# A change to a kernel

A Trainium2 kernel in raw Bass. Each change is traced through the code before it is run; then its result is given, and at the end why.

## The inputs

From the reference program:

~~~python
kernel_name = 'mk_gnn_preln_d2_gnn_r8_4f386d'
_drawn_inputs = setup_inputs
def setup_inputs(seed: int=0):
    np.random.seed(seed)
    _w = jnp.asarray
    def _rec_inputs():
        import jax
        import jax.numpy as jnp
        _gk = jax.random.key(seed)
        x = -0.0005121 + 1.001 * jax.random.normal(jax.random.fold_in(_gk, 1), (12500, 32), jnp.float32)
        src = jax.random.randint(jax.random.fold_in(_gk, 2), (400000,), 0, 12500, jnp.int32)
        dst = jax.random.randint(jax.random.fold_in(_gk, 3), (400000,), 0, 12500, jnp.int32)
        _o = jnp.argsort(dst, stable=True)
        src = src[_o]
        dst = dst[_o]
        edge_attr_32 = -9.77346e-05 + 0.999888 * jax.random.normal(jax.random.fold_in(_gk, 12), (400000, 32), jnp.float32)
        node_vec1 = jax.random.uniform(jax.random.fold_in(_gk, 13), (12500, 1), jnp.float32, 0.0, 0.999991)
        node_vec1_n2 = jax.random.uniform(jax.random.fold_in(_gk, 14), (12500, 1), jnp.float32, 0.0, 0.999991)
        return (x, src, dst, edge_attr_32, node_vec1, node_vec1_n2)
    x, src, dst, edge_attr_32, node_vec1, node_vec1_n2 = _rec_inputs()
    def _L0_gnn_setup():
        import jax, jax.numpy as jnp
        import numpy as np
        N_NODES = 12500
        N_EDGES = 200000
        D_FEAT = 32
        key = jax.random.key(seed)
        k1, k2, k3, k4, k5 = jax.random.split(key, 5)
        src_feats = jax.random.normal(k1, (N_NODES, D_FEAT), dtype=jnp.float32)
        cj = jax.random.uniform(k2, (N_NODES, 1), dtype=jnp.float32)
        ci = jax.random.uniform(k3, (N_NODES, 1), dtype=jnp.float32)
        src_idx = jax.random.randint(k4, (N_EDGES,), 0, N_NODES, dtype=jnp.int32)
        dst_idx = jax.random.randint(k5, (N_EDGES,), 0, N_NODES, dtype=jnp.int32)
        return {'src_feats': src_feats, 'cj': cj, 'ci': ci, 'src_idx': src_idx, 'dst_idx': dst_idx}
    _L0_gnn_all = _L0_gnn_setup()
    _L0_gnn_in = {k: v for k, v in _L0_gnn_all.items() if k in ()}
    del _L0_gnn_all
    def _L1_gnn_setup():
        import jax, jax.numpy as jnp
        import numpy as np
        N_NODES = 6250
        N_EDGES = 200000
        D_FEAT = 32
        key = jax.random.key(seed)
        k1, k2, k3, k4 = jax.random.split(key, 4)
        node_feat = jax.random.normal(k1, (N_NODES, D_FEAT), dtype=jnp.float32)
        edge_feat = jax.random.normal(k2, (N_EDGES, D_FEAT), dtype=jnp.float32)
        eps = jnp.zeros((1,), dtype=jnp.float32)
        src = jax.random.randint(k3, (N_EDGES,), 0, N_NODES, dtype=jnp.int64)
        dst = jax.random.randint(k4, (N_EDGES,), 0, N_NODES, dtype=jnp.int64)
        return {'node_feat': node_feat, 'edge_feat': edge_feat, 'eps': eps, 'src': src, 'dst': dst}
    _L1_gnn_all = _L1_gnn_setup()
    _L1_gnn_in = {k: v for k, v in _L1_gnn_all.items() if k in ('eps',)}
    del _L1_gnn_all
    return {'x': x, 'src': src, 'dst': dst, 'edge_attr_32': edge_attr_32, 'node_vec1': node_vec1, 'node_vec1_n2': node_vec1_n2, 'L1_gnn_eps': _L1_gnn_in['eps']}
def setup_inputs(seed=0):
    import zlib
    import numpy as np
    out = dict(_drawn_inputs(seed))
    spreads = {}
    factors = {}
    for name, (base, spread) in spreads.items():
        noise = np.random.default_rng([zlib.crc32(name.encode()), seed]).standard_normal(out[name].shape)
        drawn = base * np.exp(spread * noise) if base else spread * noise
        out[name] = jnp.asarray(drawn.astype(out[name].dtype))
    for name, factor in factors.items():
        out[name] = (out[name] * factor).astype(out[name].dtype)
    return out
~~~

## The kernel

This version passes the check below. Parts that the changes do not touch are left out, as marked.

~~~python
import concourse.bass as bass
from concourse import mybir
from contextlib import ExitStack
F32 = mybir.dt.float32
I32 = mybir.dt.int32
F16 = mybir.dt.float16
BF16 = mybir.dt.bfloat16
ALU = mybir.AluOpType
ACT = mybir.ActivationFunctionType
AX = mybir.AxisListType.X
LN_EPS = 1e-5
def gnn_two_layers(nc, x, src, dst, edge_attr, node_vec1, node_vec1_n2, eps, out):
    N, F = x.shape
    E = src.shape[0]
    P = 128
    J = 25
    UNITS = E // (P * J)
    SORTED = 3
    BATCHES = -(-UNITS // SORTED)
    LAST = UNITS - (BATCHES - 1) * SORTED
    PADDED = BATCHES * SORTED
    assert E == UNITS * P * J and UNITS <= P and BATCHES % 2 == 0
    ROUNDS = (BATCHES - 6) // 2
    SE = SORTED * J
    NP = 125
    C = N // NP
    CHUNKS = 4
    CC = C // CHUNKS
    assert N == NP * C and C == CHUNKS * CC
    BUCKETS = C // 2
    TILES = 2 * BUCKETS
    CAP = 2 * P
    SLOTS = TILES * P
    GROUP = 10
    HALF = GROUP // 2
    GROUPS = TILES // GROUP
    assert TILES == GROUPS * GROUP and GROUPS % 2 == 0 and GROUP % 2 == 0
    S = 3
    WIDE = S * F
    WS = 128
    WA = 320
    WT = 224
    UP = WA - WT
    Q = P // F
    QN = (P // Q) * C
    KQ = QN // WS
    assert Q * QN >= N and QN == KQ * WS
    ACC = QN + WA
    FARS = Q * KQ
    ROW = F + 1
    LAYERS = 2
    HELPED = CHUNKS - 1
    TO_INTEGER = 1.5 * 2.0 ** 23
    PAD = 10
    assert TILES % PAD == 0
    MESSAGES = 4
# ... lines 57 to 64 left out
    table0 = nc.dram_tensor("table0", (N, WIDE), BF16, kind="Internal").ap()
    table1 = nc.dram_tensor("table1", (N, F), F32, kind="Internal").ap()
    table0_v = table0.rearrange("(p c) f -> p c f", c=C)
    table1_v = table1.rearrange("(p c) f -> p c f", c=C)
    records = nc.dram_tensor("records", (BATCHES * SLOTS + 2 * SE * P, ROW), F32, kind="Internal").ap()
    records_b = records[0:BATCHES * SLOTS, :].rearrange("(b p t) w -> b p (t w)", p=P, t=TILES)
    ctx = ExitStack()
    with ctx:
        def sb(name, shape, dt=F32):
            return ctx.enter_context(nc.sbuf_tensor(name, shape, dt))
        def pb(name, shape, dt=F32):
            return ctx.enter_context(nc.psum_tensor(name, shape, dt))
        def sem(name):
            return ctx.enter_context(nc.semaphore(name))
        ident = sb("ident", [P, P])
        ident16 = sb("ident16", [P, P], F16)
        before = sb("before", [P, P], F16)
# ... lines 82 to 111 left out
        parts = sb("parts", [NP, C, WIDE], BF16)
# ... lines 113 to 135 left out
        second = sb("second", [P, SE])
        unhandled = sb("unhandled", [P, SE])
        outside = sb("outside", [P, SE])
        tile_rel = sb("tile_rel", [P, SE])
# ... lines 140 to 157 left out
        GE = GROUP * P
        SIZES = [2 * 2 * GE, 2 * GROUP * WA, MESSAGES * GROUP * WIDE, 2 * GE]
# ... lines 160 to 163 left out
        def dst_onehot(g, t):
            room = dst_room[:, g % 2, 0:WA] if t == 0 else dst_room[:, g % 2, WA + (t - 1) * WT:WA + t * WT]
            return room if g == 0 and t == 0 else room[:, 0:WT]
        sorted_message = arena[:, starts[2]:starts[2] + SIZES[2]].rearrange("p (k t w) -> p k t w", k=MESSAGES, t=GROUP)
        key_row = arena[0:NP, starts[3]:starts[3] + SIZES[3]].bitcast(F16).rearrange("p (k e) -> p k e", k=2)
        PIECE = CC * F
# ... lines 170 to 182 left out
        BANK = 512
# ... lines 184 to 190 left out
        far_spread = misc[:, WS:2 * WS]
        prefix = misc[:, 2 * WS:2 * WS + SORTED * BUCKETS]
        base_ps = candidates[1][:, 0:UNITS]
        most_ps = misc[0:1, 2 * WS:2 * WS + P]
        def per_layer(name):
            return [sem(f"{name}{l}") for l in range(LAYERS)]
        def per_half(name):
            return [sem(f"{name}_{h}") for h in range(2)]
        def per_layer_half(name):
            return [[sem(f"{name}{l}_{h}") for h in range(2)] for l in range(LAYERS)]
        x_loaded = [sem(f"x_loaded{k}") for k in range(CHUNKS)]
        small_loaded = sem("small_loaded")
# ... lines 203 to 208 left out
        record_loaded = per_layer_half("record_loaded")
        table_stored = per_layer("table_stored")
        scatters_begun = sem("scatters_begun")
        gathers_begun = sem("gathers_begun")
# ... lines 213 to 241 left out
        table_ready = sem("table_ready")
        part1_ready = sem("part1_ready")
        parts_ready = sem("parts_ready")
# ... lines 245 to 282 left out
        def chunk(k):
            return slice(k * CC, (k + 1) * CC)
        def per_node(t, k):
            return t[:, chunk(k)].unsqueeze(2).to_broadcast([NP, CC, F])
        def center(eng, k):
            return eng.tensor_tensor(centered[:, chunk(k), :], xs[:, chunk(k), :], per_node(mean, k), ALU.subtract)
        def add_product(eng, k):
            return eng.tensor_tensor(xs[:, chunk(k), :], xs[:, chunk(k), :], product[k], ALU.add)
        def is_first(b):
            return isinstance(b, int) and b == 0
        def left_after(b):
            return BATCHES - 1 - b if isinstance(b, int) else 2
        def over_batches(eng, body):
            for b in range(2):
                body(b, b, 1)
            with eng.Fori(0, ROUNDS) as r:
                body(r * 2 + 2, 0, r + 2)
                body(r * 2 + 3, 1, r + 2)
            for b in range(2 + 2 * ROUNDS, BATCHES):
                body(b, b % 2, b // 2 + 1)
        def ahead(l, b, h, u, g):
            if 0 <= g < GROUPS:
                return b, h, u, g
            if g >= GROUPS and l == 1 and left_after(b) > 0:
                return b + 1, 1 - h, u + h, g - GROUPS
            return None
        def over_groups(l, b, step):
            for g in range(-3 if l == 0 else -6 if is_first(b) else 0, GROUPS):
                step(g)
        def at_least(eng, semaphore, value):
            if not isinstance(value, int) or value > 0:
                eng.wait_ge(semaphore, value)
        def any_beyond(eng):
            eng.wait_ge(flag_ready, 1)
            return eng.value_load(any_far_i[0:1, 0:1], min_val=0, max_val=1)
        def is_last(b):
            return left_after(b) == 0
        def units_in(b):
            return LAST if is_last(b) else SORTED
        def all_units(b, u):
            return SORTED * (u - 1) + units_in(b)
        def batch_units(b):
            return bass.ds(b * SORTED, units_in(b))
        @block.sync
        def _(sp):
            def sp_at_least(semaphore, value):
                if not isinstance(value, int) or value > 0:
                    sp.wait_ge(semaphore, value)
                    sp.sem_inc(loads_begun, 1)
            def load_src_sorted(b, h):
                n = units_in(b)
                sp.dma_start(src_sorted[:, h, 0:n * J].rearrange("p (v j) -> p v j", j=J),
                             src_v[batch_units(b), :, :].rearrange("v p j -> p v j")).then_inc(src_sorted_loaded[h], 16)
            def load_stage(b, h):
                for v in range(units_in(b)):
                    sp.dma_start(stage[:, h, v * J:(v + 1) * J, 0:F],
                                 attr_v[bass.ds(b * SORTED + v, 1), :, :].rearrange("o p (j f) -> (o p) j f", f=F)).then_inc(stage_loaded[h], 16)
            def fill(b, h):
                sp.dma_start(records_b[bass.ds(b, 1), :, :].rearrange("o p (k n) -> (o p) k n", k=TILES // PAD),
                             pad[:].rearrange("p t w -> p (t w)").unsqueeze(1).to_broadcast([P, TILES // PAD, PAD * ROW])).then_inc(padded[h], 16)
            def load_record(l, b, h):
                sp.dma_start(record[:, h, :, :].rearrange("p t w -> p (t w)"),
                             records_b[bass.ds(b, 1), :, :].rearrange("o p n -> (o p) n")).then_inc(record_loaded[l][h], 16)
            load_src_sorted(0, 0)
            sp.dma_start(dst_first[:], dst.rearrange("(s n) -> s n", n=P * J)[:, 0:2]).then_inc(first_loaded, 16)
            sp.dma_start(dst_all[:, 0:SORTED, :], dst_pv[:, 0:SORTED, :]).then_inc(dst0_loaded, 16)
            load_stage(0, 0)
            sp_at_least(pad_ready, 2)
# ... lines 351 to 355 left out
            sp.dma_start(eps_in[:], eps.partition_broadcast(NP)).then_inc(small_loaded, 16)
            sp.dma_start(dst_all[:, SORTED:UNITS, :], dst_pv[:, SORTED:UNITS, :]).then_inc(dst_loaded, 16)
            load_src_sorted(1, 1)
            load_stage(1, 1)
            fill(1, 1)
            def step0(b, h, u):
                left = left_after(b)
                if left >= 2:
                    sp_at_least(scans_ready, b + 1)
                    load_src_sorted(b + 2, h)
                sp_at_least(scattered[h], 16 * J * all_units(b, u))
                sp_at_least(key_rows_ready[0], 2 * GROUPS * (b - 1))
                sp_at_least(dst_onehot_ready[0], GROUPS * (b - 1))
                load_record(0, b, h)
                if left >= 2:
                    load_stage(b + 2, h)
                    fill(b + 2, h)
            over_batches(sp, step0)
            def load_far(l, s):
                sp.dma_start(src_far[:], src_v[bass.ds(s, 1), :, :].rearrange("o p j -> (o p) j")).then_inc(far_loaded[l], 16)
                sp.dma_start(dst_far[:], dst_v[bass.ds(s, 1), :, :].rearrange("o p j -> (o p) j")).then_inc(far_loaded[l], 16)
                if l == 1:
                    sp.dma_start(attr.rearrange("p j f -> p (j f)"),
                                 attr_v[bass.ds(s, 1), :, :].rearrange("o p n -> (o p) n")).then_inc(far_loaded[l], 16)
            def far_loads(l):
                with sp.If(any_beyond(sp) > 0):
                    with sp.Fori(0, UNITS) as s:
                        sp_at_least(far_added[l], s * FARS + 1)
                        load_far(l, s)
                    sp_at_least(far_added[l], UNITS * FARS + 1)
# ... lines 386 to 392 left out
            def step1(b, h, u):
                left = left_after(b)
                if left >= 2:
                    sp_at_least(key_rows_ready[1], 2 * GROUPS * (b + 1))
                    sp_at_least(dst_onehot_ready[1], GROUPS * (b + 1))
                    sp_at_least(sum_ready, GROUPS * (b + 1))
                    load_record(1, b + 2, h)
# ... lines 400 to 402 left out
        def _(pool):
            pool.memset(zero[:], 0.0).then_inc(ln_eps_ready, 1)
            pool.memset(ln_eps[:], LN_EPS).then_inc(ln_eps_ready, 1)
            pool.memset(ident[:], 0.0).then_inc(pool_steps, 1)
            pool.memset(before[:], 0.5).then_inc(pool_steps, 1)
            pool.iota(bucket_iota[:], pattern=[[1, BUCKETS], [0, J]], base=0, channel_multiplier=0,
                      allow_small_or_imprecise_dtypes=True).then_inc(consts_ready, 1)
            pool.memset(not_first[:], 1.0).then_inc(pool_steps, 1)
            pool.wait_ge(pool_steps, 3)
            pool.affine_select(out=ident[:], in_=ident[:], compare_op=ALU.not_equal, fill=1.0, base=0,
                               pattern=[[-1, P]], channel_multiplier=1).then_inc(ident_ready, 1)
            pool.memset(not_first[:, :, 0:1], 0.0).then_inc(consts_ready, 1)
            pool.affine_select(out=before[:], in_=before[:], compare_op=ALU.is_ge, fill=-0.5, base=-1,
                               pattern=[[1, P]], channel_multiplier=-1).then_inc(consts_ready, 1)
            pool.memset(halves[:], 0.5).then_inc(consts_ready, 1)
            pool.memset(less_halves[:], -0.5).then_inc(consts_ready, 1)
            pool.iota(batch_start[:], pattern=[[SLOTS, BATCHES]], base=-TILES, channel_multiplier=0,
                      allow_small_or_imprecise_dtypes=True).then_inc(consts_ready, 1)
            pool.iota(trash[:], pattern=[[SE * P, 2], [P, SE]], base=BATCHES * SLOTS, channel_multiplier=1,
                      allow_small_or_imprecise_dtypes=True).then_inc(consts_ready, 1)
            pool.iota(window_iota[:], pattern=[[1, WA]], base=0, channel_multiplier=0,
                      allow_small_or_imprecise_dtypes=True).then_inc(consts_ready, 1)
            pool.iota(row_key[:], pattern=[[P, 2]], base=0, channel_multiplier=1,
                      allow_small_or_imprecise_dtypes=True).then_inc(consts_ready, 1)
            pool.iota(far_start[:], pattern=[[WS, FARS]], base=0, channel_multiplier=0,
                      allow_small_or_imprecise_dtypes=True).then_inc(consts_ready, 1)
            def scatter(b, h, u):
                pool.wait_ge(ranked, b + 1)
                pool.wait_ge(stage_loaded[h], 16 * all_units(b, u))
                pool.wait_ge(padded[h], 16 * u)
                pool.sem_inc(scatters_begun, 1)
                for e in range(units_in(b) * J):
                    pool.indirect_dma_start(
                        records, bass.IndirectOffsetOnAxis(ap=place_i[:, h, e:e + 1], axis=0),
                        stage[:, h, e, :], None).then_inc(scattered[h], 16)
            over_batches(pool, scatter)
            def far_gathers(l):
                with pool.If(any_beyond(pool) > 0):
                    pool.wait_ge(table_stored[l], 16 * CHUNKS)
                    with pool.Fori(0, UNITS) as s:
                        pool.wait_ge(far_loaded[l], (32 if l == 0 else 48) * (s + 1))
                        pool.sem_inc(gathers_begun, 1)
                        for j in range(J):
                            pool.indirect_dma_start(
                                message[:, j, :] if l == 0 else rows[:, j, :], None, table0 if l == 0 else table1,
                                bass.IndirectOffsetOnAxis(ap=src_far[:, j:j + 1], axis=0)).then_inc(far_gathered[l], 16)
            far_gathers(0)
            for k in range(HELPED):
                pool.wait_ge(product_ready, k + 1)
                add_product(pool, k).then_inc(x1_ready, 1)
                pool.wait_ge(mean_ready, k + 1)
                center(pool, k).then_inc(centered_ready, 1)
            far_gathers(1)
        @block.scalar
        def _(act):
            act.wait_ge(ln_eps_ready, 2)
            nc.scalar.activation(root_eps[:], ln_eps[:], ACT.Sqrt)
            def square(l, k):
                if l == 0 or k < HELPED:
                    act.wait_ge(centered_ready, l * CHUNKS + k + 1)
                else:
                    act.wait_ge(last_centered, 1)
                nc.scalar.activation(squares[k], centered[:, chunk(k), :], ACT.Square).then_inc(squares_ready, 1)
            def deviation(l, k):
                act.wait_ge(var_ready, l * CHUNKS + k + 1)
                nc.scalar.activation(std[:, chunk(k)], sumsq[:, chunk(k)], ACT.Sqrt, bias=ln_eps[0:NP, 0:1],
                                     scale=1.0 / F).then_inc(std_ready, 1)
            def table_part1(l, k):
                act.wait_ge(table_ready, l * CHUNKS + k + 1)
                nc.scalar.activation(parts[:, chunk(k), 0:F], centered[:, chunk(k), :], ACT.Copy).then_inc(part1_ready, 1)
            def store_table(l, k):
                if l == 0:
                    act.wait_ge(parts_ready, k + 1)
                    act.dma_start(table0_v[:, chunk(k), :], parts[:, chunk(k), :]).then_inc(table_stored[0], 16)
                else:
                    act.wait_ge(table_ready, CHUNKS + k + 1)
                    act.dma_start(table1_v[:, chunk(k), :], centered[:, chunk(k), :]).then_inc(table_stored[1], 16)
            def copy_prefix(b):
                act.wait_ge(prefix_ready, b + 1)
                nc.scalar.activation(prefix16[:, 0:units_in(b) * BUCKETS], prefix[:, 0:units_in(b) * BUCKETS], ACT.Copy).then_inc(prefix_copied, 1)
            def clear_acc(l):
                if l == 0:
                    act.wait_ge(keys_built, 2)
                else:
                    act.wait_ge(nodes_ready, CHUNKS)
                nc.scalar.activation(acc[:], zero[:, 0:1].to_broadcast([P, ACC]), ACT.Copy).then_inc(acc_zeroed, 1)
            for l in range(LAYERS):
                def node_rows():
                    for i in range(CHUNKS + 3):
                        if 0 <= i - 2 < CHUNKS:
                            deviation(l, i - 2)
                        if i < CHUNKS:
                            square(l, i)
                        if 0 <= i - 3 < CHUNKS:
                            if l == 1:
                                store_table(l, i - 3)
                            table_part1(l, i - 3)
# ... lines 500 to 502 left out
                def copy_keys(b, h, u, g):
                    nth = GROUPS * b + g
                    for k in range(2):
                        act.wait_ge(key_rows_ready[l], 2 * nth + k + 1)
                        if k == 0:
                            at_least(act, src_onehot_ready[l], 2 * nth - 2)
                        nc.scalar.activation(key_row[:, g % 2, k * HALF * P:(k + 1) * HALF * P],
                                             key_rows[k][0:NP, 0:HALF * P], ACT.Copy).then_inc(key_rows_copied[l], 1)
                def copy_candidates(b, h, u, g):
                    nth = GROUPS * b + g
                    at_least(act, sorted_done[l], nth - 3)
                    for k in range(2):
                        act.wait_ge(candidates_ready[l], 2 * nth + k + 1)
                        nc.scalar.activation(
                            sorted_message[:, (2 * h + g) % MESSAGES, k * HALF:(k + 1) * HALF, :],
                            candidates[k][:, 0:HALF * WIDE].rearrange("p (t w) -> p t w", t=HALF), ACT.Copy).then_inc(message_ready[l], 1)
                def first_part(b, h, u, g):
                    nth = GROUPS * b + g
                    at_least(act, sorted_done[l], nth - 3)
                    act.wait_ge(sum_ready, nth + 1)
                    nc.scalar.activation(sorted_message[:, (2 * h + g) % MESSAGES, :, 0:F], summed[:, (2 * h + g) % MESSAGES, :, :],
                                         ACT.Relu).then_inc(first_ready, 1)
                def second_part(b, h, u, g):
                    act.wait_ge(left_ready, GROUPS * b + g + 1)
                    nc.scalar.activation(sorted_message[:, (2 * h + g) % MESSAGES, :, F:2 * F], summed[:, (2 * h + g) % MESSAGES, :, :],
                                         ACT.Copy).then_inc(second_ready, 1)
                def copy_sorted(b, h):
                    act.wait_ge(sorted_done[l], GROUPS * (b + 1))
                    at_least(act, sorted_joined_ready[l], b)
                    nc.scalar.activation(sorted_sums[:], sorted_agg[h][0:WIDE, 0:WA], ACT.Copy).then_inc(sorted_copied[l], 1)
                if l == 0:
# ... lines 534 to 536 left out
                    clear_acc(0)
                else:
                    node_rows()
                    clear_acc(1)
                act.wait_ge(parts_ready, (l + 1) * CHUNKS)
                def step0(b, h, u):
                    if left_after(b) >= 2:
                        copy_prefix(b + 2)
                    def group(g):
                        if ahead(l, b, h, u, g + 3):
                            copy_keys(*ahead(l, b, h, u, g + 3))
                        if ahead(l, b, h, u, g + 2):
                            copy_candidates(*ahead(l, b, h, u, g + 2))
                    over_groups(l, b, group)
                    copy_sorted(b, h)
                def step1(b, h, u):
                    def group(g):
                        if ahead(l, b, h, u, g + 2):
                            second_part(*ahead(l, b, h, u, g + 2))
                        if ahead(l, b, h, u, g + 3):
                            first_part(*ahead(l, b, h, u, g + 3))
                        if g == 0 and not is_first(b):
                            copy_sorted(b - 1, 1 - h)
                        if ahead(l, b, h, u, g + 6):
                            copy_keys(*ahead(l, b, h, u, g + 6))
                    over_groups(l, b, group)
                over_batches(act, step0 if l == 0 else step1)
                if l == 1:
                    copy_sorted(BATCHES - 1, (BATCHES - 1) % 2)
                    with act.If(any_beyond(act) > 0):
                        with act.Fori(0, UNITS) as s:
                            act.wait_ge(far_sum, s + 1)
                            nc.scalar.activation(message[:, :, 0:F], attr, ACT.Relu).then_inc(far_first, 1)
                            act.wait_ge(far_left, s + 1)
                            nc.scalar.activation(message[:, :, F:2 * F], attr, ACT.Copy).then_inc(far_second, 1)
            for k in range(CHUNKS):
                act.wait_ge(result_ready, k + 1)
                act.dma_start(out_v[:, chunk(k), :], xs[:, chunk(k), :]).then_inc(out_stored, 16)
            act.wait_ge(out_stored, 16 * CHUNKS)
        @block.tensor
        def _(pe):
            pe.wait_ge(ident_ready, 1)
            pe.wait_ge(spread_ready, 1)
            nc.tensor.matmul(base_ps, spread[:], ident[0:UNITS, 0:UNITS], start=True, stop=True).then_inc(base_spread, 1)
            def prefixes(b):
                pe.wait_ge(scans_ready, b + 1)
                n = units_in(b)
                for v in range(n):
                    for w in range(n):
                        last = nc.tensor.matmul(prefix[:, v * BUCKETS:(v + 1) * BUCKETS],
                                                before[:] if w == v else halves[:] if w < v else less_halves[:],
                                                counts[:, w, J - 1:BUCKETS * J:J], start=(w == 0), stop=(w == n - 1))
                last.then_inc(prefix_ready, 1)
            pe.wait_ge(consts_ready, 5)
            prefixes(0)
            prefixes(1)
            pe.wait_ge(dve_consts, 4)
            for l in range(LAYERS):
                def turn_keys(b, h, u, g):
                    nth = GROUPS * b + g
                    if g == 0:
                        pe.wait_ge(record_loaded[l][h], 16 * u)
                    for k in range(2):
                        at_least(pe, key_rows_copied[l], 2 * nth - 1 + k if not (isinstance(nth, int) and nth == 0) else 0)
                        for t in range(HALF):
                            tile = g * GROUP + k * HALF + t
                            column = record16[:, h, tile, 2 * F:2 * F + 1].to_broadcast([P, NP])
                            last = nc.tensor.transpose(key_rows[k][0:NP, t * P:(t + 1) * P], column, ident16[:])
                        last.then_inc(key_rows_ready[l], 1)
                def pick(b, h, u, g):
                    nth = GROUPS * b + g
                    if isinstance(nth, int) and nth == 0:
                        pe.wait_ge(parts_ready, (l + 1) * CHUNKS)
                    pe.wait_ge(src_onehot_ready[l], 2 * nth + 2)
                    if l == 0:
                        for k in range(2):
                            at_least(pe, message_ready[l], 2 * nth - 1 + k if not (isinstance(nth, int) and nth == 0) else 0)
                            for t in range(HALF):
                                tile = k * HALF + t
                                bucket = (g * GROUP + tile) // 2
                                for o in range(2):
                                    last = nc.tensor.matmul(candidates[k][:, t * WIDE:(t + 1) * WIDE],
                                                            src_onehot[:, g % 2, o, tile * P:(tile + 1) * P],
                                                            parts[:, 2 * bucket + o, :], start=(o == 0), stop=(o == 1))
                            last.then_inc(candidates_ready[l], 1)
                    else:
                        at_least(pe, sum_ready, nth - 1)
                        for tile in range(GROUP):
                            bucket = (g * GROUP + tile) // 2
                            for n, (i, o) in enumerate([(i, o) for i in reversed(range(S)) for o in range(2)]):
                                last = nc.tensor.matmul(candidates[g % 2][:, tile * F:(tile + 1) * F],
                                                        src_onehot[:, g % 2, o, tile * P:(tile + 1) * P],
                                                        parts[:, 2 * bucket + o, i * F:(i + 1) * F],
                                                        start=(n == 0), stop=(n == 2 * S - 1))
                        last.then_inc(candidates_ready[l], 1)
                def products(b, h, u, g):
                    nth = GROUPS * b + g
                    agg = sorted_agg[h][0:WIDE, 0:WA]
                    if g == 0:
                        at_least(pe, sorted_copied[l], b - 1)
                    pe.wait_ge(dst_onehot_ready[l], nth + 1)
                    pe.wait_ge(message_ready[l], 2 * nth + 2 if l == 0 else nth + 1)
                    for t in range(GROUP):
                        into = agg if g == 0 and t == 0 else agg[:, UP * (t % 2):UP * (t % 2) + WT]
                        last = nc.tensor.matmul(into, sorted_message[:, (2 * h + g) % MESSAGES, t, :],
                                                dst_onehot(g, t), start=(g == 0 and t == 0),
                                                stop=(g == GROUPS - 1 and t == GROUP - 1))
                    last.then_inc(sorted_done[l], 1)
                def join_sorted(b):
                    pe.wait_ge(sorted_copied[l], b + 1)
                    if not is_first(b):
                        pe.wait_ge(acc_added[l], b)
                    nc.tensor.matmul(sorted_joined, join[:], sorted_sums[:], start=True, stop=True).then_inc(sorted_joined_ready[l], 1)
                def step0(b, h, u):
                    if left_after(b) >= 2:
                        prefixes(b + 2)
                    def group(g):
                        if ahead(l, b, h, u, g + 3):
                            turn_keys(*ahead(l, b, h, u, g + 3))
                        if g >= 0:
                            products(b, h, u, g)
                        if ahead(l, b, h, u, g + 2):
                            pick(*ahead(l, b, h, u, g + 2))
                    over_groups(l, b, group)
                    join_sorted(b)
                    if is_last(b):
                        pe.wait_ge(most_ready, 1)
                        nc.tensor.transpose(most_ps, most[:], ident[:]).then_inc(most_turned, 1)
                def step1(b, h, u):
                    def group(g):
                        if ahead(l, b, h, u, g + 6):
                            turn_keys(*ahead(l, b, h, u, g + 6))
                        if ahead(l, b, h, u, g + 4):
                            pick(*ahead(l, b, h, u, g + 4))
                        if g >= 0:
                            products(b, h, u, g)
                        if g == 1 and not is_first(b):
                            join_sorted(b - 1)
                    over_groups(l, b, group)
                over_batches(pe, step0 if l == 0 else step1)
                if l == 1:
                    join_sorted(BATCHES - 1)
                with pe.If(any_beyond(pe) > 0):
                    with pe.Fori(0, UNITS) as s:
                        with pe.Fori(0, FARS) as w:
                            if l == 0:
                                pe.wait_ge(far_gathered[l], 16 * J * (s + 1))
                            else:
                                pe.wait_ge(far_message, s + 1)
                            pe.wait_ge(far_onehot[l], s * FARS + w + 1)
# ... lines 687 to 696 left out
        def _(dve):
            steps = [0]
            def link(ins):
                steps[0] += 1
                ins.then_inc(dve_steps, 1)
                dve.wait_ge(dve_steps, steps[0])
            def mean_of(l, k):
                link(nc.vector.reduce_sum(sums[:, chunk(k)], xs[:, chunk(k), :], AX))
                last = nc.vector.tensor_scalar(mean[:, chunk(k)], sums[:, chunk(k)], 1.0 / F, None, ALU.mult)
                if l == 1 and k < HELPED:
                    last.then_inc(mean_ready, 1)
                else:
                    link(last)
                    center(nc.vector, k).then_inc(centered_ready if l == 0 else last_centered, 1)
            def sum_squares(l, k):
                dve.wait_ge(squares_ready, l * CHUNKS + k + 1)
                nc.vector.reduce_sum(sumsq[:, chunk(k)], squares[k], AX).then_inc(var_ready, 1)
            def table_rows(l, k):
                dve.wait_ge(std_ready, l * CHUNKS + k + 1)
                link(nc.vector.reciprocal(rstd[:, chunk(k)], std[:, chunk(k)]))
                if l == 0:
                    link(nc.vector.tensor_tensor(rstd[:, chunk(k)], rstd[:, chunk(k)], cj[:, chunk(k)], ALU.mult))
                nc.vector.scalar_tensor_tensor(centered[:, chunk(k), :], centered[:, chunk(k), :], 0.0,
                                               per_node(rstd, k), ALU.max, ALU.mult).then_inc(table_ready, 1)
            def table_parts(l, k):
                dve.wait_ge(part1_ready, l * CHUNKS + k + 1)
                part = [parts[:, chunk(k), i * F:(i + 1) * F] for i in range(S)]
                left = left_over[k % len(left_over)]
                link(nc.vector.tensor_tensor(left, centered[:, chunk(k), :], part[0], ALU.subtract))
                link(nc.vector.tensor_copy(part[1], left))
                nc.vector.tensor_tensor(part[2], left, part[1], ALU.subtract).then_inc(parts_ready, 1)
            def node_rows(l):
                for i in range(CHUNKS + 3):
                    if l == 0 and i == 0:
                        dve.wait_ge(small_loaded, 48)
                    if i < CHUNKS:
                        sum_squares(l, i)
                    if 0 <= i - 1 < CHUNKS:
                        table_rows(l, i - 1)
                    if 0 <= i - 2 < CHUNKS:
                        table_parts(l, i - 2)
            RANK1 = 8 + SORTED + 2 * SORTED - 1
            def rank_within(b, h, u):
                nth = [0]
                n = units_in(b)
                w = n * J
                def step(ins):
                    nth[0] += 1
                    ins.then_inc(rank1_steps, 1)
                    dve.wait_ge(rank1_steps, b * RANK1 + nth[0])
                dve.wait_ge(src_sorted_loaded[h], 16 * u)
                sources = src_sorted[:, h, 0:w]
                step(nc.vector.tensor_scalar(scaled[:, 0:w], sources, 1.0 / C, 0.5 / C - 0.5, ALU.mult, ALU.add))
                step(nc.vector.tensor_scalar(row_of[:, 0:w], scaled[:, 0:w], TO_INTEGER, TO_INTEGER, ALU.add, ALU.subtract))
                step(nc.vector.scalar_tensor_tensor(col_of[:, 0:w], row_of[:, 0:w], -float(C), sources, ALU.mult, ALU.add))
                step(nc.vector.tensor_scalar(scaled[:, 0:w], col_of[:, 0:w], 0.5, -0.25, ALU.mult, ALU.add))
                step(nc.vector.tensor_scalar(bucket_of[:, 0:w], scaled[:, 0:w], TO_INTEGER, TO_INTEGER, ALU.add, ALU.subtract))
                step(nc.vector.tensor_copy(bucket16[:, 0:w], bucket_of[:, 0:w]))
                step(nc.vector.scalar_tensor_tensor(odd[:, 0:w], bucket_of[:, 0:w], -2.0, col_of[:, 0:w], ALU.mult, ALU.add))
                step(nc.vector.scalar_tensor_tensor(src_key[:, 0:w], odd[:, 0:w], float(P), row_of[:, 0:w], ALU.mult, ALU.add))
                for v in range(n):
                    step(nc.vector.tensor_tensor(
                        in_bucket[:, v, :].rearrange("p (g j) -> p g j", j=J), bucket_iota[:],
                        bucket16[:, v * J:(v + 1) * J].unsqueeze(1).to_broadcast([P, BUCKETS, J]), ALU.is_equal))
                for v in range(n):
                    for some in (slice(0, BUCKETS * J // 2), slice(BUCKETS * J // 2, BUCKETS * J)):
                        last = nc.vector.tensor_tensor_scan(counts[:, v, some], not_first[:].rearrange("p g j -> p (g j)")[:, some],
                                                            in_bucket[:, v, some], 0.0, ALU.mult, ALU.add)
                        if v < n - 1 or some.start == 0:
                            step(last)
                last.then_inc(scans_ready, 1)
                assert n < SORTED or nth[0] == RANK1
            RANK2 = 2 * SORTED + 1 + 13
            def rank_all(b, h, u):
                nth = [0]
                n = units_in(b)
                w = n * J
                def step(ins):
                    nth[0] += 1
                    ins.then_inc(rank2_steps, 1)
                    dve.wait_ge(rank2_steps, b * RANK2 + nth[0])
                dve.wait_ge(prefix_copied, b + 1)
                for v in range(n):
                    step(nc.vector.tensor_tensor(
                        counts[:, v, :].rearrange("p (g j) -> p g j", j=J), counts[:, v, :].rearrange("p (g j) -> p g j", j=J),
                        prefix16[:, v * BUCKETS:(v + 1) * BUCKETS].unsqueeze(2).to_broadcast([P, BUCKETS, J]), ALU.add))
                for v in range(n):
                    step(nc.vector.tensor_tensor(counts[:, v, :], counts[:, v, :], in_bucket[:, v, :], ALU.mult))
                for v in range(n):
                    last = nc.vector.reduce_sum(rank[:, v * J:(v + 1) * J],
                                                counts[:, v, :].rearrange("p (g j) -> p j g", j=J), AX)
                step(last)
                rel = key[:, batch_units(b), :].rearrange("p o j -> p (o j)")
                r, q, q2, bad = rank[:, 0:w], place[:, 0:w], place2[:, 0:w], unhandled[:, 0:w]
                step(nc.vector.tensor_scalar(r, r, P + 0.25, TO_INTEGER, ALU.add, ALU.add))
                step(nc.vector.tensor_scalar(r, r, TO_INTEGER, None, ALU.subtract))
                step(nc.vector.tensor_scalar(q, r, float(TILES), batch_start[:, bass.ds(b, 1)], ALU.mult, ALU.add))
                step(nc.vector.scalar_tensor_tensor(q2, bucket_of[:, 0:w], 2.0, q, ALU.mult, ALU.add))
                step(nc.vector.tensor_scalar(second[:, 0:w], r, float(P + 1), None, ALU.is_ge))
                step(nc.vector.scalar_tensor_tensor(q, second[:, 0:w], 1.0 - P * TILES, q2, ALU.mult, ALU.add))
                step(nc.vector.scalar_tensor_tensor(tile_rel[:, 0:w], second[:, 0:w], -float(UP), rel, ALU.mult, ALU.add))
                step(nc.vector.tensor_scalar(outside[:, 0:w], tile_rel[:, 0:w], float(WT), None, ALU.is_ge))
                step(nc.vector.scalar_tensor_tensor(outside[:, 0:w], tile_rel[:, 0:w], 0.0, outside[:, 0:w], ALU.is_lt, ALU.max))
                step(nc.vector.scalar_tensor_tensor(bad, r, 1.0, outside[:, 0:w], ALU.is_lt, ALU.max))
                step(nc.vector.scalar_tensor_tensor(bad, r, float(CAP + 1), bad, ALU.is_ge, ALU.max))
                step(nc.vector.tensor_tensor(q2, q, trash[:, h, 0:w], ALU.subtract))
                step(nc.vector.tensor_tensor(q2, q2, bad, ALU.mult))
                at_least(dve, scattered[h], 16 * SE * (u - 1))
                nc.vector.tensor_tensor(place_i[:, h, 0:w], q, q2, ALU.subtract)
                nc.vector.tensor_copy(stage16[:, h, 0:w, 2 * F], src_key[:, 0:w])
                nc.vector.tensor_copy(stage16[:, h, 0:w, 2 * F + 1], tile_rel[:, 0:w])
                nc.vector.tensor_scalar(rel, bad, 16385.0, -1.0, ALU.mult, ALU.add).then_inc(ranked, 1)
                assert n < SORTED or nth[0] == RANK2
            for q in range(Q):
                last = nc.vector.memset(quarter[q * F:(q + 1) * F, :], float(q))
            link(last)
            link(nc.vector.memset(pad[:], 0.0))
            nc.vector.memset(pad16[:, :, 2 * F + 1:2 * F + 2], -1.0).then_inc(pad_ready, 2)
            dve.wait_ge(first_loaded, 16)
            nc.vector.tensor_copy(spread[:], dst_first[:, 0:1].to_broadcast([UNITS, P])).then_inc(spread_ready, 1)
            dve.wait_ge(consts_ready, 7)
            rank_within(0, 0, 1)
            nc.vector.memset(base[:, UNITS:PADDED], float(Q * QN))
            nc.vector.memset(key[:, UNITS:PADDED, :], -1.0)
            dve.wait_ge(base_spread, 1)
            link(nc.vector.tensor_copy(base[:, 0:UNITS], base_ps))
            base_v = base[:].rearrange("p (b v) -> p b v", v=SORTED)
            link(nc.vector.tensor_reduce(batch_base[:], base_v, AX, ALU.min))
            link(nc.vector.tensor_copy(base_v, batch_base[:].unsqueeze(2).to_broadcast([P, BATCHES, SORTED])))
            under_start = record[:, 1, :, :].rearrange("p t w -> p (t w)").bitcast(F16)
            def destination_keys(some):
                n = len(range(UNITS)[some])
                link(nc.vector.tensor_tensor(key[:, some, :], dst_all[:, some, :],
                                             base[:, some].unsqueeze(2).to_broadcast([P, n, J]), ALU.subtract))
                under = under_start[:, 0:n * J].rearrange("p (s j) -> p s j", j=J)
                link(nc.vector.tensor_scalar(under, key[:, some, :], 0.0, 16384.0, ALU.is_lt, ALU.mult))
                link(nc.vector.tensor_tensor(key[:, some, :], key[:, some, :], under, ALU.max))
            dve.wait_ge(dst0_loaded, 16)
            destination_keys(slice(0, SORTED))
            rank_all(0, 0, 1)
            for k in range(CHUNKS):
                dve.wait_ge(x_loaded[k], 16)
                mean_of(0, k)
            dve.wait_ge(dst_loaded, 16)
            destination_keys(slice(SORTED, UNITS))
            dve.sem_inc(keys_built, 2)
            rank_within(1, 1, 1)
            node_rows(0)
            rank_all(1, 1, 1)
            link(nc.vector.tensor_scalar(eps1[:], eps_in[:], 1.0, None, ALU.add))
            link(nc.vector.tensor_scalar(quarter_of[:], batch_base[:], float(QN), None, ALU.is_ge))
            for q in range(2, Q):
                link(nc.vector.scalar_tensor_tensor(quarter_of[:], batch_base[:], float(q * QN), quarter_of[:], ALU.is_ge, ALU.add))
            link(nc.vector.scalar_tensor_tensor(in_quarter[:], quarter_of[:], -float(QN), batch_base[:], ALU.mult, ALU.add))
            link(nc.vector.tensor_copy(local_i[:], in_quarter[:]))
            link(nc.vector.tensor_scalar(mine[:], quarter_of[:], quarter[:, 0:1], None, ALU.is_equal))
# ... lines 853 to 859 left out
            for q in range(Q):
                link(nc.vector.tensor_scalar(quarter_is[:, q:q + 1], quarter[:], float(q), None, ALU.is_equal))
            for l in range(LAYERS):
                def src_onehots(b, h, u, g):
                    nth = GROUPS * b + g
                    dve.wait_ge(key_rows_copied[l], 2 * nth + 2)
                    at_least(dve, candidates_ready[l], 2 * nth - 2 if l == 0 else nth - 1)
                    for o in range(2):
                        nc.vector.tensor_scalar(src_onehot[:, g % 2, o, :], key_row[:, g % 2, :], row_key[0:NP, o:o + 1],
                                                None, ALU.is_equal).then_inc(src_onehot_ready[l], 1)
                        if l == 0:
                            dve.wait_ge(src_onehot_ready[l], 2 * nth + o + 1)
                def dst_onehots(b, h, u, g):
# ... lines 873 to 879 left out
                    for t in range(GROUP):
                        tile = g * GROUP + t
                        last = nc.vector.tensor_scalar(dst_onehot(g, t), window_iota[:, 0:WA if tile == 0 else WT], dst_rel[:, h, tile:tile + 1],
                                                       None, ALU.is_equal)
                        if l == 0 and t % run == run - 1 and t < GROUP - 1:
                            last.then_inc(dst_paused[l], 1)
                            dve.wait_ge(dst_paused[l], nth * ((GROUP - 1) // run) + t // run + 1)
                    last.then_inc(dst_onehot_ready[l], 1)
                def add_attr(b, h, u, g):
                    nth = GROUPS * b + g
                    dve.wait_ge(candidates_ready[1], nth + 1)
                    if g == 0:
                        dve.wait_ge(record_loaded[1][h], 16 * u)
                    nc.vector.tensor_tensor(summed[:, (2 * h + g) % MESSAGES, :, :], candidates[g % 2][:, 0:GROUP * F].rearrange("p (t f) -> p t f", f=F),
                                            record[:, h, g * GROUP:(g + 1) * GROUP, 0:F], ALU.add).then_inc(sum_ready, 1)
                def after_first(b, h, u, g):
                    dve.wait_ge(first_ready, GROUPS * b + g + 1)
                    nc.vector.scalar_tensor_tensor(summed[:, (2 * h + g) % MESSAGES, :, :], summed[:, (2 * h + g) % MESSAGES, :, :], 0.0,
                                                   sorted_message[:, (2 * h + g) % MESSAGES, :, 0:F], ALU.max, ALU.subtract).then_inc(left_ready, 1)
                def third_part(b, h, u, g):
                    dve.wait_ge(second_ready, GROUPS * b + g + 1)
                    m = sorted_message[:, (2 * h + g) % MESSAGES, :, :]
                    nc.vector.tensor_tensor(m[:, :, 2 * F:3 * F], summed[:, (2 * h + g) % MESSAGES, :, :], m[:, :, F:2 * F],
                                            ALU.subtract).then_inc(message_ready[1], 1)
                def far_windows():
                    for j in range(J):
                        last = nc.vector.tensor_scalar(far_onehots[:, j, :], window_iota[:, 0:WS], far_key[:, j:j + 1], None, ALU.is_equal)
                    return last
                def add_sorted(b):
                    first = dve.value_load(local_i[0:1, bass.ds(b, 1)], min_val=0, max_val=QN - 1)
                    dve.wait_ge(sorted_joined_ready[l], b + 1)
                    if is_first(b):
                        dve.wait_ge(acc_zeroed, l + 1)
                    else:
                        dve.wait_ge(acc_added[l], b)
                    window = acc[:, bass.ds(first, WA)]
                    nc.vector.scalar_tensor_tensor(window, sorted_joined, mine[:, bass.ds(b, 1)], window, ALU.mult, ALU.add).then_inc(acc_added[l], 1)
                def step0(b, h, u):
                    if left_after(b) >= 2:
                        rank_within(b + 2, h, u + 1)
                    if is_last(b):
                        dve.wait_ge(ranked, BATCHES)
                        nc.vector.reduce_max(most[:], key[:].rearrange("p s j -> p (s j)"), AX).then_inc(most_ready, 1)
                    def group(g):
                        if ahead(l, b, h, u, g + 1):
                            dst_onehots(*ahead(l, b, h, u, g + 1))
                        if ahead(l, b, h, u, g + 3):
                            src_onehots(*ahead(l, b, h, u, g + 3))
# ... lines 928 to 930 left out
                    add_sorted(b)
                    if is_last(b):
                        dve.wait_ge(most_turned, 1)
                        link(nc.vector.reduce_max(any_far[:], most_ps, AX))
                        nc.vector.tensor_scalar(any_far_i[:], any_far[:], float(WS), None, ALU.is_ge).then_inc(flag_ready, 1)
                def step1(b, h, u):
                    def group(g):
# ... lines 938 to 941 left out
                        if ahead(l, b, h, u, g + 3):
                            add_attr(*ahead(l, b, h, u, g + 3))
                        if g == 2 and not is_first(b):
                            add_sorted(b - 1)
                        if ahead(l, b, h, u, g + 1):
# ... lines 947 to 957 left out
                with dve.If(any_beyond(dve) > 0):
                    dve.wait_ge(table_stored[l], 16 * CHUNKS)
                    dve.sem_inc(far_added[l], 1)
                    with dve.Fori(0, UNITS) as s:
                        dve.wait_ge(far_loaded[l], (32 if l == 0 else 48) * (s + 1))
                        keys = key[:, bass.ds(s, 1), :].rearrange("p o j -> p (o j)")
                        nc.vector.tensor_scalar(far[:], keys, float(WS), None, ALU.is_ge).then_inc(far_steps[l], 1)
                        dve.wait_ge(far_steps[l], 2 * s + 1)
                        nc.vector.scalar_tensor_tensor(far_dst[:], dst_far[:], 1.0, far[:], ALU.add, ALU.mult).then_inc(far_steps[l], 1)
                        if l == 1:
                            dve.wait_ge(far_gathered[l], 16 * J * (s + 1))
                            nc.vector.tensor_tensor(attr, attr, rows, ALU.add).then_inc(far_sum, 1)
                            dve.wait_ge(far_first, s + 1)
                            nc.vector.scalar_tensor_tensor(attr, attr, 0.0, message[:, :, 0:F],
# ... lines 972 to 975 left out
                        with dve.Fori(0, Q) as q:
                            with dve.Fori(0, KQ) as k:
# ... lines 978 to 988 left out
                                nc.vector.scalar_tensor_tensor(window, far_spread, quarter_is[:, bass.ds(q, 1)], window,
                                                               ALU.mult, ALU.add).then_inc(far_added[l], 1)
                    dve.wait_ge(far_added[l], UNITS * FARS + 1)
                dve.sem_inc(acc_final, 1)
                dve.wait_ge(carry_ready, l + 1)
                link(nc.vector.tensor_tensor(acc[:, 0:WA], acc[:, 0:WA], sorted_joined, ALU.add))
                def read_nodes(k):
                    turned = acc[:, 0:QN].rearrange("p (r c) -> p c r", c=C)[:, chunk(k), :]
                    nc.vector.transpose(nodes[k], turned).then_inc(nodes_ready, 1)
                if l == 0:
                    for k in range(CHUNKS):
                        read_nodes(k)
                    for i in range(CHUNKS + 1):
                        if i < CHUNKS:
                            dve.wait_ge(nodes_ready, i + 1)
                            nc.vector.tensor_tensor(product[i], product[i], per_node(ci, i), ALU.mult).then_inc(product_ready, 1)
                        if 0 <= i - 1 < HELPED:
                            dve.wait_ge(x1_ready, i)
# ... lines 1007 to 1017 left out
_INS = ['x', 'src', 'dst', 'edge_attr_32', 'node_vec1', 'node_vec1_n2', 'L1_gnn_eps']
def kernel(**inputs):
# ... lines 1020 to 1024 left out
    for name in _INS:
        a = np.ascontiguousarray(inputs[name])
        arrays[f"in_{name}"] = a
        args.append(nc.dram_tensor(f"in_{name}", a.shape, mybir.dt.from_np(a.dtype), kind="ExternalInput").ap())
    out = nc.dram_tensor("out", inputs['x'].shape, F32, kind="ExternalOutput").ap()
# ... lines 1030 to 1033 left out
~~~

## The check

Each version is built for the chip and then run in the instruction-level simulator with its race detector on. The run must end, and the outputs must be finite and agree with the reference within bounds. A version can fail by a data race, a semaphore race, a deadlock, NaN or inf, wrong values, a read of memory that it has not written, or a refusal by the build. The simulator fills memory that was never written with NaN and refuses most reads of bytes that still belong to an earlier tile.

## Change 1, to the kernel above

~~~diff
--- before.py
+++ after.py
@@ -319,6 +319,8 @@
             return left_after(b) == 0
         def units_in(b):
             return LAST if is_last(b) else SORTED
+        def up(b):
+            return 0 if is_last(b) and LAST < SORTED else UP
         def all_units(b, u):
             return SORTED * (u - 1) + units_in(b)
         def batch_units(b):
@@ -469,6 +471,8 @@
                                      scale=1.0 / F).then_inc(std_ready, 1)
             def table_part1(l, k):
                 act.wait_ge(table_ready, l * CHUNKS + k + 1)
+                if l == 1 and k == 0:
+                    act.wait_ge(table_stored[0], 16 * CHUNKS)
                 nc.scalar.activation(parts[:, chunk(k), 0:F], centered[:, chunk(k), :], ACT.Copy).then_inc(part1_ready, 1)
             def store_table(l, k):
                 if l == 0:
@@ -572,6 +576,7 @@
             for k in range(CHUNKS):
                 act.wait_ge(result_ready, k + 1)
                 act.dma_start(out_v[:, chunk(k), :], xs[:, chunk(k), :]).then_inc(out_stored, 16)
+            act.wait_ge(table_stored[1], 16 * CHUNKS)
             act.wait_ge(out_stored, 16 * CHUNKS)
         @block.tensor
         def _(pe):
@@ -637,7 +642,7 @@
                     pe.wait_ge(dst_onehot_ready[l], nth + 1)
                     pe.wait_ge(message_ready[l], 2 * nth + 2 if l == 0 else nth + 1)
                     for t in range(GROUP):
-                        into = agg if g == 0 and t == 0 else agg[:, UP * (t % 2):UP * (t % 2) + WT]
+                        into = agg if g == 0 and t == 0 else agg[:, up(b) * (t % 2):up(b) * (t % 2) + WT]
                         last = nc.tensor.matmul(into, sorted_message[:, (2 * h + g) % MESSAGES, t, :],
                                                 dst_onehot(g, t), start=(g == 0 and t == 0),
                                                 stop=(g == GROUPS - 1 and t == GROUP - 1))
@@ -794,7 +799,7 @@
                 step(nc.vector.scalar_tensor_tensor(q2, bucket_of[:, 0:w], 2.0, q, ALU.mult, ALU.add))
                 step(nc.vector.tensor_scalar(second[:, 0:w], r, float(P + 1), None, ALU.is_ge))
                 step(nc.vector.scalar_tensor_tensor(q, second[:, 0:w], 1.0 - P * TILES, q2, ALU.mult, ALU.add))
-                step(nc.vector.scalar_tensor_tensor(tile_rel[:, 0:w], second[:, 0:w], -float(UP), rel, ALU.mult, ALU.add))
+                step(nc.vector.scalar_tensor_tensor(tile_rel[:, 0:w], second[:, 0:w], -float(up(b)), rel, ALU.mult, ALU.add))
                 step(nc.vector.tensor_scalar(outside[:, 0:w], tile_rel[:, 0:w], float(WT), None, ALU.is_ge))
                 step(nc.vector.scalar_tensor_tensor(outside[:, 0:w], tile_rel[:, 0:w], 0.0, outside[:, 0:w], ALU.is_lt, ALU.max))
                 step(nc.vector.scalar_tensor_tensor(bad, r, 1.0, outside[:, 0:w], ALU.is_lt, ALU.max))
~~~

### Trace

1. Hunks, in order.
- New helper `up(b)`: 0 when `is_last(b) and LAST < SORTED`, else `UP`.
- `table_part1`: at l=1, k=0, ScalarE waits for `table_stored[0]` at 16*CHUNKS before it writes `parts`.
- End of the ScalarE block: wait on `table_stored[1]` at 16*CHUNKS.
- `products`: the PSUM column offset of odd tiles becomes `up(b) * (t % 2)`.
- `rank_all`: the factor in `tile_rel` becomes `-float(up(b))`.

2. Numbers. E = 400000 and P*J = 3200, so UNITS = 125. BATCHES = 42 and LAST = 125 - 123 = 2. UP = 320 - 224 = 96. ROUNDS = 18: the hardware loop covers b = 2..37, and b = 38..41 are Python integers. `left_after` gives 2 for an expression, so `up` gives 96 there; only b = 41 gives 0.

3. Do producer and consumer see the same batch as last? `units_in(b)` in `rank_all` already depends on the same test. The call that ranks batch 41 is in left-out lines, but a loop expression can reach at most 37 + 2 = 39 with a look-ahead of two, so batch 41 would come as an integer. `products(b, h, u, g)` in both layers is called with the own b of the static tail. Both sides use 0 for batch 41 and 96 elsewhere.

4. Do the matmul shapes hold? For b = 41, g=0,t=0 writes `agg` 0:320 with start=True, against the WA-wide one-hot. Every other tile writes `agg[:, 0:224]`, against `room[:, 0:WT]`, 224 wide. Widths match, and the output stays in one bank.

5. Is any column read unwritten, or its accumulation lost? The first matmul covers all 320 columns, clears the bits and sets them for its columns; the Trainium skill's PSUM page says a later matmul without the first flag then adds. Columns 224:320 get only the first tile's product, whose accepted `tile_rel` is below 224, so zeros. `copy_sorted` reads 0:WA, all written.

6. Does the destination arithmetic agree? An edge with rank above 128 gets place index one tile later (`1.0 - P * TILES`), the odd tile. Formerly rel - 96 plus offset 96 gave rel; now rel - 0 plus offset 0 gives rel. With rel = 0 the product is -0.0 and -0.0 + 0 is 0, equal in the comparison. The immediate -0.0 is an ordinary fp32 value.

7. Is coverage reduced in batch 41? Two units hold 6400 edges; at 32 edges per node they span about 200 nodes, with a spread of a few. The window from the first destination is 224 wide, so `tile_rel >= WT` should not occur. Should an edge exceed it, `bad` is 1, `rel` becomes 16384, `any_far_i` is raised and the far path adds it, while its record goes to trash. Values stay right either way. The old form needed rel >= 96 for odd tiles, a bound that now drops out to rel >= 0.

8. Can the wait on `table_stored[0]` hang? The layer-0 copies are issued by ScalarE itself in `store_table(0, k)`, each +16. Their call sites are in left-out ScalarE lines; the existing far branches of GpSimd and VectorE already need all four before layer 1. Four copies give exactly 64. The target is the full total, so no partial mix of increments from several DMAs can meet it early, which is what the DMA page of the Trainium skill warns about.

9. Does the wait cover every overwrite of `parts`? ScalarE overwrites chunk 0 only after it, and later chunks follow on the same queue. VectorE writes parts 1 and 2 in layer 1 after `part1_ready` reaches CHUNKS + k + 1, an increment that follows the wait. The DMA reads of `parts` are thus ordered before both writers.

10. Does the final wait on `table_stored[1]` complete? In `node_rows` for l=1, i - 3 runs 0,1,2,3, and each calls `store_table(1, ...)`: four DMAs, 64. Those depend on `table_ready` up to 8, which VectorE gives from its own layer-1 node rows before the result. Before the Block's end no engine waits on anything ScalarE does after this point, so no cycle forms.

11. Name clash: no printed line rebinds `up` or adds an operand of a new type; `-float(up(b))` is a Python number at build time.

12. Weighing. Riskiest is the shifted accumulation of batch 41, closed by `up(b)` standing in both the `tile_rel` line and the `into` line. The added waits only take full totals of DMAs already issued. The forecast is a pass, with left-out call sites as the remaining doubt.

Verdict before the run: it passes the check (chance of passing: 95 in 100).

### Result

The version passed the check. It also gave the right result on a Trainium2 chip.

## Why change 1 passed

A near version failed with a data race:

~~~text
RaceCondition: Single-core race (core 0)
WRITE(parts) without proper synchronization with prior op READ(parts) that updates table_stored0 to 16, but this WRITE only waited on table_stored0 >= 0. The prior op is SDMA packets on HWDGE queue of Activation (qActDynamicHW) engines 0,1,2,3,4 (#0 on engine 0).
Prior Instruction I-2468 : ACT DMACopy wait:S[parts_ready]>=1 out=[dt.bfloat16@table0_set:[[9600, 125], [1, 2400]]] in=[dt.bfloat16@parts_set:[[9600, 125], [1, 2400]]] queue=qActDynamicHW mode=Copy oob_is_err=True cce_op=AluOpType.bypass single_packet=False ant_dge_precooked=True  update:S[table_stored0]+=16
[cut]
~~~

From that version to this one:

~~~diff
--- before.py
+++ after.py
@@ -472,4 +472,6 @@
             def table_part1(l, k):
                 act.wait_ge(table_ready, l * CHUNKS + k + 1)
+                if l == 1 and k == 0:
+                    act.wait_ge(table_stored[0], 16 * CHUNKS)
                 nc.scalar.activation(parts[:, chunk(k), 0:F], centered[:, chunk(k), :], ACT.Copy).then_inc(part1_ready, 1)
             def store_table(l, k):
@@ -575,4 +577,5 @@
                 act.wait_ge(result_ready, k + 1)
                 act.dma_start(out_v[:, chunk(k), :], xs[:, chunk(k), :]).then_inc(out_stored, 16)
+            act.wait_ge(table_stored[1], 16 * CHUNKS)
             act.wait_ge(out_stored, 16 * CHUNKS)
         @block.tensor
~~~

The tightest place is the reuse of `parts`. `store_table(0, k)` lets four DMAs read it, and `table_part1(1, k)` later overwrites it. The near version lacked `act.wait_ge(table_stored[0], 16 * CHUNKS)`. Its message names a WRITE(parts) that waited only on `table_stored0 >= 0` against the copy that raises it to 16. The writer is likely the ScalarE copy into `parts[:, chunk(k), 0:F]`. The wait takes the full 64, and VectorE's later writes follow through `part1_ready`.

The kernel before the change had no such line and passed. Its likely protection was the far branch, where `dve.wait_ge(table_stored[l], 16 * CHUNKS)` stands under `any_beyond(dve) > 0`. The 0.5 and -0.5 prefixes with `P + 0.25` centre the rank, so a bucket splits near its middle. Batch 41 spans about 200 nodes, so its odd tiles begin near 100. With `-float(UP)`, some there likely fell below 96, became `bad`, and raised the flag. `up(b)` = 0 removes those cases, the branch is likely skipped, and its wait with it. The flag's value is not printed. The rule that a DMA's read must be complete before an overwrite is the message's; the DMA page adds that only the full total counts.

The trace in hindsight. The forecast was right. Step 9 decided it, by ordering all four DMA reads before both writers of `parts`. Step 8 is false in "already need all four before layer 1": those waits stand under `any_beyond(...) > 0`, so they bind only when the flag is at least 1. Step 7 saw that the bound of 96 drops out, but did not follow this to a skipped far branch, so it missed why the new wait became necessary. Steps 3 and 8 rested on left-out call sites, for ranking batch 41 and for the layer-0 stores; the pass settles in the simulator that neither breaks the run, and the chip gave the right result.

To carry over. When a change of numbers can stop a conditional branch from being taken, check which semaphore waits stand only in that branch, and whether a buffer read by a DMA is later overwritten without them.
